# A change to a kernel

A Trainium2 kernel in Tile for eight cores. Each change is traced through the code before it is run; then its result is given, and at the end why.

## The inputs

From the reference program:

~~~python
kernel_name = 'mk_prb_d1_jaxref_r8_953e90'
~~~

The reference program's inputs, by name, type and shape, before any split over the cores:

~~~text
L0_attn_x: bfloat16 [8, 512, 128]
L0_attn_Wq: bfloat16 [128, 128]
L0_attn_bq: bfloat16 [128]
L0_attn_Wk: bfloat16 [128, 128]
L0_attn_bk: bfloat16 [128]
L0_attn_Wv: bfloat16 [128, 128]
L0_attn_bv: bfloat16 [128]
L0_attn_Wpos: bfloat16 [128, 128]
L0_attn_Wf: bfloat16 [128, 128]
L0_attn_bf: bfloat16 [128]
L0_attn_u: bfloat16 [16, 8]
L0_attn_v: bfloat16 [16, 8]
L0_attn_gamma: bfloat16 [128]
L0_attn_beta: bfloat16 [128]
L0_ffn_W13: bfloat16 [8, 128, 688]
L0_ffn_W2: bfloat16 [8, 344, 128]
L0_ffn_Wr: bfloat16 [128, 8]
~~~

## The kernel

This version passes the check below.

~~~python
import math
import ml_dtypes
import numpy as np
from concourse import mybir
BF = mybir.dt.bfloat16
F32 = mybir.dt.float32
A = mybir.AluOpType
AF = mybir.ActivationFunctionType
AX = mybir.AxisListType
S, D, H, HD, E, F = 512, 128, 16, 8, 8, 344
EPS = 1e-5
SCALE = 1.0 / math.sqrt(128.0)
N1 = 2
def input_shard_spec():
    return {"L0_attn_x": (("core_a", "core_b", "hbm"), None, None)}
def _tables():
    w = 1.0 / 10000.0 ** (np.arange(0.0, D, 2.0) / D)
    w2 = np.concatenate([w, w])[:, None]
    m = np.arange(S)[None, :]
    c_tab = np.cos((S - 1 - m) * w2)
    s_tab = np.sin((S - 1 - m) * w2)
    def pe(pos):
        return np.concatenate([np.sin(pos * w[:, None]), np.cos(pos * w[:, None])], 0)
    sel = np.zeros((128, 4, 144))
    for s in range(4):
        for b in range(4):
            h = 4 * b + s
            for c in range(8):
                sel[32 * b + c, s, 8 * h + c] = 1
            sel[32 * b + 8, s, 128 + h] = 1
    keep = np.ones((128, 64))
    keep[127, 48:] = 0
    p = np.arange(128)[:, None]
    c = np.arange(128)[None, :]
    mask_u = (p >= c).astype(np.float32)
    slot = np.concatenate([((p // 8) % 4 == s) for s in range(4)] + [(p // 8 == h) for h in range(16)], 1)
    iota = np.tile(np.arange(8.0), (128, 4))
    parts = dict(
        ident=np.eye(128), slot=slot, iota=iota,
        c0=c_tab[:, :256], s0=s_tab[:, :256], c1=c_tab[:, 256:], s1=s_tab[:, 256:],
        pl=pe(m), pu=pe(m - S), mu=mask_u, keep=keep, sel=sel.reshape(128, -1),
    )
    off, at = {}, 0
    for k, v in parts.items():
        off[k] = (at, at + v.shape[1])
        at += v.shape[1]
    return np.concatenate(list(parts.values()), 1).astype(ml_dtypes.bfloat16), off
def kernel(tc, ins, outs):
    nc = tc.nc
    out = outs[0]
    g = {k.replace("L0_", "").replace("attn_", "").replace("ffn_", ""): v for k, v in ins.items()}
    consts, off = _tables()
    cd = nc.inline_tensor(consts, name="k_consts")
    early = off["c0"][0]
    with tc.sbuf_pool(name="sb", bufs=1) as sb, tc.sbuf_pool(name="wk", bufs=3) as wk, tc.sbuf_pool(
        name="ep", bufs=8
    ) as ep, tc.psum_pool(name="ps", bufs=1) as ps:
        def bank(tag, dt=F32, n=512):
            return ps.tile([128, n], dt, tag=tag, bufs=6 if tag == "sc" else 1, name=tag)
        dmy = sb.tile([128, 2], F32, name="dmy")
        nc.vector.memset(dmy[:], 1.0)
        nc.scalar.activation(out=dmy[:, 1:2], in_=dmy[:, 0:1], func=AF.Sqrt)
        rows = sb.tile([8, 128], BF, name="rows")
        nc.vector.memset(rows[:], 0.0)
        rows2 = sb.tile([2, 128], BF, name="rows2")
        ones = sb.tile([128, 512], BF, name="ones")
        nc.vector.memset(ones[:], 1.0)
        x = sb.tile([128, 4, 128], BF, name="x")
        nc.sync.dma_start(out=x[:], in_=g["x"][0, :, :].rearrange("(p t) d -> p t d", t=4))
        ct = sb.tile([128, consts.shape[1]], BF, name="ct")
        nc.scalar.dma_start(out=ct[:, 0:early], in_=cd[:, 0:early])
        wr = sb.tile([128, 8], BF, name="wr")
        wqkv = sb.tile([128, 3, 128], BF, name="wqkv")
        w13 = sb.tile([128, E, 2 * F], BF, name="w13")
        wpos = sb.tile([128, 128], BF, name="wpos")
        wpv = g["Wpos"].rearrange("(w two) c -> two w c", two=2)
        w2 = sb.tile([128, E, 3, 128], BF, name="w2")
        wf = sb.tile([128, 128], BF, name="wf")
        def row(t, i, n, eng):
            src = g[n]
            src = src[:, :].flatten() if len(src.shape) == 2 else src[:]
            eng.dma_start(out=t[i : i + 1, :], in_=src.rearrange("(a b) -> a b", a=1))
        nc.scalar.dma_start(out=wqkv[:, 0, :], in_=g["Wq"][:, :])
        for i, n in enumerate(("bq", "u", "v", "gamma", "beta")):
            row(rows, i, n, nc.sync)
        nc.scalar.dma_start(out=wr[:], in_=g["Wr"][:, :])
        nc.sync.dma_start(out=wpos[0:64, :], in_=wpv[0, :, :])
        nc.sync.dma_start(out=wpos[64:128, :], in_=wpv[1, :, :])
        nc.sync.dma_start(out=ct[:, early : off["pl"][0]], in_=cd[:, early : off["pl"][0]])
        nc.sync.dma_start(out=w13[:, 0:1, :], in_=g["W13"][0:1, :, :].rearrange("e p f -> p e f"))
        nc.sync.dma_start(out=wqkv[:, 1, :], in_=g["Wk"][:, :])
        nc.sync.dma_start(out=wqkv[:, 2, :], in_=g["Wv"][:, :])
        nc.sync.dma_start(out=w13[:, 1:N1, :], in_=g["W13"][1:N1, :, :].rearrange("e p f -> p e f"))
        for e0, e1 in ((0, N1), (N1, E)):
            for k in range(3):
                n = 128 if k < 2 else 88
                nc.sync.dma_start(
                    out=w2[0:n, e0:e1, k, :],
                    in_=g["W2"][e0:e1, 128 * k : 128 * k + n, :].rearrange("e p d -> p e d"),
                )
            if e0 == 0:
                nc.sync.dma_start(out=ct[:, off["pl"][0] :], in_=cd[:, off["pl"][0] :])
                for i, n in enumerate(("bv", "bf")):
                    row(rows2, i, n, nc.sync)
                nc.sync.dma_start(out=wf[:], in_=g["Wf"][:, :])
        nc.sync.dma_start(out=w13[:, N1:E, :], in_=g["W13"][N1:E, :, :].rearrange("e p f -> p e f"))
        def c_(k):
            return ct[:, off[k][0] : off[k][1]]
        ident = c_("ident")
        slot0 = off["slot"][0]
        pl, pu = c_("pl"), c_("pu")
        muu = c_("mu").bitcast(mybir.dt.uint16)
        va_ = sb.tile([128, 4, 16, 32], BF, name="vaug")
        nc.gpsimd.memset(va_[:], 0.0)
        nc.gpsimd.memset(va_[:, :, :, 8:9], 1.0)
        rp = sb.tile([128, 16, 513], BF, name="rp")
        nc.gpsimd.memset(rp[:, :, 512:513], 0.0)
        zT = sb.tile([128, 513], BF, name="zT")
        nc.gpsimd.memset(zT[:, 512:513], 0.0)
        st = sb.tile([128, 4, 6], F32, name="st")
        mv = sb.tile([128, 4, 2], F32, name="mv")
        for t in range(4):
            nc.vector.bn_stats(st[:, t, :], x[:, t, :])
        for t in range(4):
            nc.vector.bn_aggr(mv[:, t, :], st[:, t, :])
        va = sb.tile([128, 2, 4], F32, name="va")
        nc.vector.tensor_scalar(out=va[:, 0, :], in0=mv[:, :, 1], scalar1=EPS, scalar2=None, op0=A.add)
        nc.vector.tensor_scalar(
            out=va[:, 1, :], in0=mv[:, :, 1], scalar1=1.0 + EPS, scalar2=EPS * EPS, op0=A.mult, op1=A.add
        )
        rstd = sb.tile([128, 2, 4], F32, name="rstd")
        nc.scalar.activation(out=va[:], in_=va[:], func=AF.Sqrt)
        nc.scalar.activation(out=dmy[:, 1:2], in_=va[:, 0, 0:1], func=AF.Silu)
        nc.vector.reciprocal(rstd[:], va[:])
        xn = sb.tile([128, 4, 128], BF, name="xn")
        z = sb.tile([128, 4, 128], BF, name="z")
        for dst, i in ((z, 1), (xn, 0)):
            for t in range(4):
                nc.vector.tensor_scalar(
                    out=dst[:, t, :], in0=x[:, t, :], scalar1=mv[:, t, 0:1], scalar2=rstd[:, i, t : t + 1],
                    op0=A.subtract, op1=A.mult,
                )
        xT = sb.tile([128, 512], BF, name="xT")
        xnT = sb.tile([128, 512], BF, name="xnT")
        def transposed(src, tag):
            p = ps.tile([128, 512], BF, tag=tag, bufs=6 if tag == "sc" else 1, name="tp")
            for t in range(4):
                nc.tensor.transpose(p[:, 128 * t : 128 * t + 128], src[:, t, :], ident)
            return p
        lg = bank("ud")
        def p_logits():
            for t in range(4):
                nc.tensor.matmul(
                    lg[:, 8 * t : 8 * t + 8], lhsT=xT[:, 128 * t : 128 * t + 128], rhs=wr[:], start=True, stop=True
                )
            nc.tensor.matmul(lg[:, 32:40], lhsT=ones[:, 0:128], rhs=wr[:], start=True, stop=True)
        col = sb.tile([128, 8], F32, name="col")
        col2 = sb.tile([128, 2], F32, name="col2")
        betac = sb.tile([128, 1], BF, name="betac")
        wg = sb.tile([128, 3, 128], BF, name="wg")
        bias = sb.tile([128, 2], F32, name="bias")
        tmpb = sb.tile([128, 1], F32, name="tmpb")
        bvt = sb.tile([128, 1], BF, name="bvt")
        dg = sb.tile([128, 3, 128], BF, name="dg")
        wpt = sb.tile([128, 256], BF, name="wpt")
        wps = sb.tile([128, 16, 256], BF, name="wps")
        zb = sb.tile([128, 1], F32, name="zb")
        zb16 = sb.tile([128, 1], BF, name="zb16")
        kb16 = sb.tile([128, 1], BF, name="kb16")
        kb = sb.tile([128, 1], F32, name="kb")
        qu = sb.tile([128, 512], BF, name="qu")
        qv = sb.tile([128, 512], BF, name="qv")
        kmat = sb.tile([128, 512], BF, name="kmat")
        km = sb.tile([128, 4, 512], BF, name="km")
        qss = sb.tile([128, 512], F32, name="qss")
        sdg = sb.tile([128, 64], F32, name="sdg")
        vss = sb.tile([128, 512], BF, name="vss")
        z4 = zT[:, 0:512].rearrange("k (p t) -> k t p", t=4)
        z41 = zT[:, 1:513].rearrange("k (p t) -> k t p", t=4)
        def p_z():
            nc.scalar.activation(
                out=z4, in_=transposed(z, "sc")[:].rearrange("k (t p) -> k t p", t=4), func=AF.Identity, accum_out=zb[:]
            )
            nc.vector.tensor_scalar(out=zb16[:], in0=zb[:], scalar1=-1.0 / S, scalar2=None, op0=A.mult)
        def p_cols():
            cp = ps.tile([128, 8], BF, tag="sc", bufs=6, name="cp")
            nc.tensor.transpose(cp[:], rows[:], ident[0:8, 0:8])
            nc.vector.tensor_copy(out=col[:], in_=cp[:])
            nc.vector.tensor_copy(out=betac[:], in_=col[:, 4:5])
            nc.vector.tensor_scalar(out=wg[:, 0, :], in0=wqkv[:, 0, :], scalar1=col[:, 3:4], scalar2=None, op0=A.mult)
            bp = bank("sc")
            nc.tensor.matmul(bp[:, 0:1], lhsT=wqkv[:, 0, :], rhs=betac[:], start=True, stop=True)
            nc.vector.tensor_tensor(out=tmpb[:], in0=bp[:, 0:1], in1=col[:, 0:1], op=A.add)
            nc.vector.tensor_scalar(out=bias[:, 0:2], in0=col[:, 1:3], scalar1=tmpb[:], scalar2=None, op0=A.add)
        def p_cols2():
            cp = ps.tile([128, 2], BF, tag="sc", bufs=6, name="cp2")
            nc.tensor.transpose(cp[:], rows2[:], ident[0:2, 0:2])
            nc.vector.tensor_copy(out=col2[:], in_=cp[:])
            bp = bank("sc")
            nc.tensor.matmul(bp[:, 1:2], lhsT=wqkv[:, 2, :], rhs=betac[:], start=True, stop=True)
            nc.vector.tensor_tensor(out=bvt[:], in0=bp[:, 1:2], in1=col2[:, 0:1], op=A.add)
            nc.vector.tensor_scalar(out=dg[:, 1, :], in0=ident, scalar1=col2[:, 1:2], scalar2=None, op0=A.mult)
        def p_wpos():
            wp = ps.tile([128, 128], BF, tag="sc", bufs=6, name="wp")
            nc.tensor.transpose(wp[:], wpos[:], ident)
            nc.vector.tensor_copy(out=wpt[:, 0:128], in_=wp[:])
            nc.vector.tensor_scalar(out=wpt[:, 128:192], in0=wp[:, 64:128], scalar1=-1.0, scalar2=None, op0=A.mult)
            nc.vector.tensor_copy(out=wpt[:, 192:256], in_=wp[:, 0:64])
        def p_wps(h):
            nc.gpsimd.tensor_scalar(
                out=wps[:, h, :], in0=wpt[:], scalar1=ct[:, slot0 + 4 + h : slot0 + 5 + h], scalar2=0.0,
                op0=A.mult, op1=A.add,
            )
        def p_q():
            pr = bank("sc")
            nc.tensor.matmul(pr[:], lhsT=wg[:, 0, :], rhs=zT[:, 0:512], start=True, stop=True)
            nc.scalar.activation(out=qv[:], in_=pr[:], func=AF.Identity, bias=bias[:, 1:2])
            nc.scalar.activation(out=qu[:], in_=pr[:], func=AF.Identity, bias=bias[:, 0:1])
        def p_kb():
            nc.vector.tensor_scalar(out=wg[:, 1:3, :], in0=wqkv[:, 1:3, :], scalar1=col[:, 3:4], scalar2=None, op0=A.mult)
            kp = bank("ud")
            nc.tensor.matmul(kp[:, 0:1], lhsT=wg[:, 1, :], rhs=zb16[:], start=True, stop=True)
            nc.vector.tensor_copy(out=kb16[:], in_=kp[:, 0:1])
            nc.vector.tensor_copy(out=kb[:], in_=kb16[:])
        def p_k():
            pr = bank("sc")
            nc.tensor.matmul(pr[:], lhsT=wg[:, 1, :], rhs=zT[:, 0:512], start=True, stop=True)
            nc.scalar.activation(out=kmat[:], in_=pr[:], func=AF.Identity, bias=kb[:])
        def p_km(s):
            nc.gpsimd.tensor_scalar(
                out=km[:, s, :], in0=kmat[:], scalar1=ct[:, slot0 + s : slot0 + s + 1], scalar2=0.0,
                op0=A.mult, op1=A.add,
            )
        def p_v():
            vp = bank("sc")
            for t in range(4):
                nc.tensor.matmul(
                    vp[:, 128 * t : 128 * t + 128], lhsT=zT[:, 128 * t : 128 * t + 128], rhs=wg[:, 2, :],
                    start=True, stop=True,
                )
            nc.scalar.copy(va_[:, :, :, 0:8], vp[:].rearrange("p (t h d) -> p t h d", t=4, d=8))
        def p_sq():
            nc.vector.tensor_scalar(out=dg[:, 0, :], in0=ident, scalar1=bias[:, 0:1], scalar2=None, op0=A.mult)
            nc.vector.tensor_scalar(out=dg[:, 2, :], in0=ident, scalar1=kb[:], scalar2=None, op0=A.mult)
            qs = bank("rv")
            for t in range(4):
                o = qs[:, 128 * t : 128 * t + 128]
                nc.tensor.matmul(o, lhsT=z4[:, t, :], rhs=wg[:, 0, :], start=True, stop=False)
                nc.tensor.matmul(o, lhsT=ones[:, 0:128], rhs=dg[:, 0, :], start=False, stop=True)
            nc.vector.tensor_copy(out=qss[:], in_=qs[:])
        def p_sk():
            ks = bank("rv")
            for t in range(4):
                nc.tensor.matmul(
                    ks[:, 128 * t : 128 * t + 128], lhsT=z41[:, t, :], rhs=wg[:, 1, :], start=True, stop=False
                )
                nc.tensor.matmul(
                    ks[:, 128 * t : 128 * t + 128], lhsT=ones[:, 0:128], rhs=dg[:, 2, :], start=False, stop=True
                )
            nc.vector.tensor_tensor(out=qss[:], in0=ks[:], in1=qss[:], op=A.mult)
            nc.vector.tensor_reduce(
                out=sdg[:], in_=qss[:].rearrange("p (h d) -> p h d", d=8), axis=AX.X, op=A.add
            )
        def p_sv():
            vs = bank("sc")
            for t in range(4):
                nc.tensor.matmul(
                    vs[:, 128 * t : 128 * t + 128], lhsT=z41[:, t, :], rhs=wg[:, 2, :], start=True, stop=True
                )
            nc.vector.tensor_copy(out=vss[:], in_=vs[:])
        def rotate(h, eng):
            tt = wk.tile([128, 2, 2, 256], BF, name="tt")
            for i in range(2):
                r = bank("sc")
                for k in range(2):
                    nc.tensor.matmul(
                        r[:, 256 * k : 256 * k + 256],
                        lhsT=wps[:, h, 128 * k : 128 * k + 128],
                        rhs=qv[:, 256 * i : 256 * i + 256],
                        start=True,
                        stop=True,
                    )
                nc.vector.tensor_tensor(
                    out=tt[:, i].rearrange("p k c -> p (k c)"),
                    in0=r[:],
                    in1=ct[:, off["c0"][0] + 512 * i : off["c0"][0] + 512 * i + 512],
                    op=A.mult,
                )
            eng.tensor_tensor(
                out=rp[:, h, 0:512].rearrange("p (i c) -> p i c", i=2), in0=tt[:, :, 0, :], in1=tt[:, :, 1, :], op=A.add
            )
        xcs = {}
        def scaled(e, tag):
            cb = ps.tile([128, 2, 512], BF, tag=tag, bufs=6 if tag == "sc" else 1, name="cb")
            for k in range(2):
                for t in range(4):
                    nc.tensor.transpose(
                        cb[:, k, 128 * t : 128 * t + 128], cw[:, t, e + k : e + k + 1].to_broadcast([128, 128]), ident
                    )
            xc = sb.tile([128, 2, 512], BF, name=f"xc{e}")
            nc.vector.tensor_tensor(
                out=xc[:], in0=cb[:],
                in1=xnT[:].rearrange("p (a c) -> p a c", a=1).to_broadcast([128, 2, 512]), op=A.mult,
            )
            xcs[e], xcs[e + 1] = xc[:, 0, :], xc[:, 1, :]
        def hidden1(e, f, t0, nt):
            n = 128 if f < 2 else 88
            c0, c1 = 128 * t0, 128 * (t0 + nt)
            h1 = bank("sc")
            nc.tensor.matmul(
                h1[0:n, 0 : c1 - c0], lhsT=w13[:, e, 128 * f : 128 * f + n], rhs=xnT[:, c0:c1], start=True, stop=True
            )
            sl = wk.tile([128, 512], BF, name="sl", bufs=4)
            nc.scalar.activation(out=sl[0:n, 0 : c1 - c0], in_=h1[0:n, 0 : c1 - c0], func=AF.Silu)
            return sl
        def hidden3(e, f, t0, nt, sl, copy=False):
            n = 128 if f < 2 else 88
            c0, c1 = 128 * t0, 128 * (t0 + nt)
            cn = c1 - c0
            h3 = bank("sc")
            nc.tensor.matmul(
                h3[0:n, 0:cn], lhsT=w13[:, e, F + 128 * f : F + 128 * f + n], rhs=xcs[e][:, c0:c1],
                start=True, stop=True,
            )
            hh = wk.tile([128, 512], BF, name="hh", bufs=4)
            if copy:
                h3s = wk.tile([128, 512], BF, name="h3s")
                nc.scalar.copy(h3s[0:n, 0:cn], h3[0:n, 0:cn])
                h3 = h3s
            nc.vector.tensor_tensor(out=hh[0:n, 0:cn], in0=h3[0:n, 0:cn], in1=sl[0:n, 0:cn], op=A.mult)
            return hh
        def ffn(e0, e1, y, between, depth=2, halves=0):
            todo = [(e, f, 0, 4) for e in range(e0, e1 - halves) for f in range(3)]
            for t0 in (0, 2) if halves else ():
                todo += [(e, f, t0, 2) for e in range(e1 - halves, e1) for f in range(3)]
            put = []
            for i, (e, f, t0, nt) in enumerate(todo):
                put += [(i, t) for t in range(t0, t0 + nt)]
            def where(t):
                return (y[t // 2], t % 2) if halves else (y, t)
            ends = {}
            for i, t in put:
                k = t // 2 if halves else 0
                ends.setdefault(k, [(i, t), None])[1] = (i, t)
            hs = {}
            for i in range(len(todo) + depth):
                if i < len(todo):
                    hs[i] = hidden3(*todo[i], hidden1(*todo[i]))
                j = i - depth
                if j >= 0:
                    e, f, t0, nt = todo[j]
                    n = 128 if f < 2 else 88
                    hh = hs.pop(j)
                    for t in range(t0, t0 + nt):
                        yb_, k = where(t)
                        first, last = ends[t // 2 if halves else 0]
                        nc.tensor.matmul(
                            yb_[:, 128 * k : 128 * k + 128],
                            lhsT=hh[0:n, 128 * (t - t0) : 128 * (t - t0) + 128],
                            rhs=w2[0:n, e, f, :],
                            start=(j, t) == first,
                            stop=(j, t) == last,
                            skip_group_check=True,
                        )
                for fn in between.get(i, ()):
                    fn()
        cw = sb.tile([128, 4, 8], BF, name="cw")
        def p_route():
            swr = sb.tile([128, 8], F32, name="swr")
            nc.vector.tensor_copy(out=swr[:], in_=lg[:, 32:40])
            ms = sb.tile([128, 4, 8], F32, name="ms")
            nc.vector.tensor_tensor(
                out=ms[:],
                in0=mv[:, :, 0:1].to_broadcast([128, 4, 8]),
                in1=swr[:].rearrange("p (a e) -> p a e", a=1).to_broadcast([128, 4, 8]),
                op=A.mult,
            )
            lc = sb.tile([128, 4, 8], F32, name="lc")
            nc.vector.tensor_tensor(
                out=lc[:], in0=lg[:, 0:32].rearrange("p (t e) -> p t e", t=4), in1=ms[:], op=A.subtract
            )
            mx = sb.tile([128, 4, 8], F32, name="mx")
            mi = sb.tile([128, 4, 8], mybir.dt.uint32, name="mi")
            for t in range(4):
                nc.vector.max(mx[:, t, :], lc[:, t, :])
            for t in range(4):
                nc.vector.max_index(mi[:, t, :], mx[:, t, :], lc[:, t, :])
            dl = sb.tile([128, 4], F32, name="dl")
            nc.vector.tensor_tensor(out=dl[:], in0=mx[:, :, 0], in1=mx[:, :, 1], op=A.subtract)
            nc.vector.tensor_tensor(out=dl[:], in0=dl[:], in1=rstd[:, 0, :], op=A.mult)
            th = sb.tile([128, 4], F32, name="th")
            nc.scalar.activation(out=th[:], in_=dl[:], func=AF.Tanh, scale=0.5)
            mif = sb.tile([128, 4, 2], F32, name="mif")
            nc.vector.tensor_copy(out=mif[:], in_=mi[:, :, 0:2])
            cwp = sb.tile([128, 2, 4, 8], F32, name="cwp")
            for k in range(2):
                nc.vector.tensor_tensor(
                    out=cwp[:, k],
                    in0=c_("iota").rearrange("p (t e) -> p t e", t=4),
                    in1=mif[:, :, k : k + 1].to_broadcast([128, 4, 8]),
                    op=A.is_equal,
                )
            w12 = sb.tile([128, 4, 2], F32, name="w12")
            nc.vector.tensor_scalar(out=w12[:, :, 0], in0=th[:], scalar1=0.5, scalar2=0.5, op0=A.mult, op1=A.add)
            nc.vector.tensor_scalar(out=w12[:, :, 1], in0=th[:], scalar1=-0.5, scalar2=0.5, op0=A.mult, op1=A.add)
            for k in range(2):
                nc.vector.tensor_tensor(
                    out=cwp[:, k], in0=cwp[:, k], in1=w12[:, :, k : k + 1].to_broadcast([128, 4, 8]), op=A.mult
                )
            nc.vector.tensor_tensor(out=cw[:], in0=cwp[:, 0], in1=cwp[:, 1], op=A.add)
        def rot_half(h, i, tt, tag):
            r = bank(tag)
            for k in range(2):
                nc.tensor.matmul(
                    r[:, 256 * k : 256 * k + 256],
                    lhsT=wps[:, h, 128 * k : 128 * k + 128],
                    rhs=qv[:, 256 * i : 256 * i + 256],
                    start=True,
                    stop=True,
                )
            nc.vector.tensor_tensor(
                out=tt[:, i].rearrange("p k c -> p (k c)"),
                in0=r[:],
                in1=ct[:, off["c0"][0] + 512 * i : off["c0"][0] + 512 * i + 512],
                op=A.mult,
            )
        avs, es = [], {}
        def values(s):
            av = bank("rv")
            for J in range(4):
                for B in range(4):
                    nc.tensor.matmul(
                        av[32 * B : 32 * B + 32, :],
                        lhsT=va_[:, J, 4 * B + s, :],
                        rhs=es[4 * s + J][:, B, :],
                        start=J == 0,
                        stop=J == 3,
                        tile_position=(0, 32 * B),
                        skip_group_check=True,
                    )
            a = sb.tile([128, 512], BF, name=f"avs{s}")
            nc.vector.tensor_copy(out=a[:], in_=av[:])
            avs.append(a)
        def quad(n, fills):
            s, J = divmod(n, 4)
            scs = []
            ud = bank("ud")
            ee = ep.tile([128, 4, 512], BF, name="ee")
            es[n] = ee
            c0 = max(0, 128 * J - 1)
            c1 = 128 * J + 127
            lo = 1 if J == 0 else 0
            ks = slice(128 * J, 128 * J + 128)
            tt = wk.tile([128, 2, 2, 256], BF, name="tt") if s < 3 else None
            hr = 4 * J + s + 1
            place = {} if s == 3 else {-1: 0, 3: 1}
            if s in (1, 2) and J == 1:
                place = {0: 0, 3: 1}
            if -1 in place:
                rot_half(hr, 0, tt, "sc" if n == 0 else "rv")
            for B in range(4):
                nc.tensor.matmul(
                    ud[:, 128 * B + lo : 128 * B + 128], lhsT=pu[:, ks],
                    rhs=rp[:, 4 * B + s, 128 * J + lo : 128 * J + 128],
                    start=True, stop=True, skip_group_check=True,
                )
            for B in range(4):
                h = 4 * B + s
                sc = bank("sc")
                scs.append(sc)
                if J:
                    nc.tensor.matmul(
                        sc[:, 0:c0], lhsT=pu[:, ks], rhs=rp[:, h, 1 : 128 * J],
                        start=True, stop=False, skip_group_check=True,
                    )
                nc.tensor.matmul(
                    sc[:, c0:512], lhsT=pl[:, ks], rhs=rp[:, h, c0:512],
                    start=J == 0, stop=False, skip_group_check=True,
                )
                nc.vector.copy_predicated(sc[:, c0:c1], muu[:, lo:128], ud[:, 128 * B + lo : 128 * B + 128])
                if B in fills:
                    fills[B]()
                if B in place:
                    rot_half(hr, place[B], tt, "sc" if place[B] else "rv")
            if s < 3:
                (nc.vector if J == 3 else nc.gpsimd).tensor_tensor(
                    out=rp[:, hr, 0:512].rearrange("p (i c) -> p i c", i=2),
                    in0=tt[:, :, 0, :], in1=tt[:, :, 1, :], op=A.add,
                )
            if s and J == 0:
                values(s - 1)
            for B in range(4):
                nc.tensor.matmul(
                    scs[B][:],
                    lhsT=km[32 * B : 32 * B + 32, s, ks],
                    rhs=qu[32 * B : 32 * B + 32, :],
                    start=False,
                    stop=True,
                    tile_position=(32 * B, 0),
                    skip_group_check=True,
                )
            for B in range(4):
                nc.scalar.activation(out=ee[:, B, :], in_=scs[B][:], func=AF.Exp, scale=SCALE)
            nc.gpsimd.affine_select(
                out=ee[:, :, c0:c1], in_=ee[:, :, c0:c1], pattern=[[0, 4], [-1, 128 - lo]],
                compare_op=A.not_equal, fill=0.0, base=-lo, channel_multiplier=1,
            )
        w = sb.tile([128, 4, 16], BF, name="w")
        wv = sb.tile([128, 4, 144], BF, name="wv")
        def p_w():
            nc.scalar.activation(out=w[:].rearrange("p t h -> p (t h)"), in_=sdg[:], func=AF.Exp, scale=SCALE)
            nc.vector.tensor_tensor(
                out=wv[:, :, 128:144], in0=w[:], in1=c_("keep").rearrange("p (t h) -> p t h", t=4), op=A.mult
            )
            nc.vector.tensor_tensor(
                out=wv[:, :, 0:128].rearrange("p t (h d) -> p t h d", d=8),
                in0=vss[:].rearrange("p (t h d) -> p t h d", t=4, d=8),
                in1=wv[:, :, 128:144].rearrange("p t (h a) -> p t h a", a=1).to_broadcast([128, 4, 16, 8]),
                op=A.mult,
            )
        at = sb.tile([128, 4, 128], BF, name="at")
        aT = sb.tile([128, 512], BF, name="aT")
        yb = sb.tile([128, 512], F32, name="yb")
        mines = [sb.tile([128, 256], BF, name=f"mine{i}") for i in range(2)]
        everys = [sb.tile([128, 8, 256], BF, name=f"every{i}") for i in range(2)]
        def p_tk(i):
            tk = bank("rv")
            for k in range(2):
                t = 2 * i + k
                o = tk[:, 144 * k : 144 * k + 144]
                nc.tensor.matmul(o, lhsT=ident, rhs=wv[:, t, :], start=True, stop=False)
                for s in range(4):
                    nc.tensor.matmul(
                        o,
                        lhsT=avs[s][:].rearrange("k (p t) -> k t p", t=4)[:, t, :],
                        rhs=ct[:, off["sel"][0] + 144 * s : off["sel"][0] + 144 * s + 144],
                        start=False,
                        stop=s == 3,
                    )
            tkv = tk[:, 0:288].rearrange("p (t c) -> p t c", t=2)
            rc = sb.tile([128, 2, 16], F32, name=f"rc{i}")
            nc.vector.reciprocal(rc[:], tkv[:, :, 128:144])
            nc.vector.tensor_tensor(
                out=at[:, 2 * i : 2 * i + 2, :].rearrange("p t (h d) -> p t h d", d=8),
                in0=tkv[:, :, 0:128].rearrange("p t (h d) -> p t h d", d=8),
                in1=rc[:].rearrange("p t (h a) -> p t h a", a=1).to_broadcast([128, 2, 16, 8]),
                op=A.mult,
            )
        def p_aT():
            nc.vector.tensor_copy(out=aT[:], in_=transposed(at, "rv")[:])
        def p_out():
            fo = bank("rv")
            for t in range(4):
                o = fo[:, 128 * t : 128 * t + 128]
                nc.tensor.matmul(o, lhsT=aT[:, 128 * t : 128 * t + 128], rhs=wf[:], start=True, stop=True)
            nc.vector.tensor_tensor(out=yb[:], in0=fo[:], in1=ya[:], op=A.add)
        with tc.manual_schedule(engines={mybir.EngineType.PE, mybir.EngineType.Pool}):
            wu = bank("rv")
            for i in range(7):
                nc.tensor.matmul(wu[:], lhsT=ones[:, 0:128], rhs=ones[:], start=True, stop=True)
            nc.scalar.copy(xT[:], transposed(x, "sc")[:])
            p_z()
            nc.vector.tensor_copy(out=xnT[:], in_=transposed(xn, "sc")[:])
            p_cols()
            p_wpos()
            p_wps(0)
            p_logits()
            p_q()
            p_kb()
            p_route()
            rotate(0, nc.vector)
            for h in (4, 8, 12):
                p_wps(h)
            first = [(e, f) for e in range(N1) for f in range(3)]
            sls, hhs = {}, {}
            def g1(i):
                sls[i] = hidden1(*first[i], 0, 4)
            def g3(i):
                hhs[i] = hidden3(*first[i], 0, 4, sls.pop(i), copy=True)
            def gy(i):
                e, f = first[i]
                n = 128 if f < 2 else 88
                hh = hhs.pop(i)
                for t in range(4):
                    nc.tensor.matmul(
                        yp[:, 128 * t : 128 * t + 128], lhsT=hh[0:n, 128 * t : 128 * t + 128], rhs=w2[0:n, e, f, :],
                        start=i == 0 and t == 0, stop=False, skip_group_check=True,
                    )
            g1(0)
            p_k()
            g1(1)
            rotate(4, nc.gpsimd)
            g1(2)
            p_km(0)
            p_wps(1)
            p_wps(5)
            scaled(0, "rv")
            yp = bank("rv")
            g3(0)
            rotate(8, nc.gpsimd)
            g3(1)
            g3(2)
            gy(0)
            g1(3)
            g3(3)
            rotate(12, nc.vector)
            gy(1)
            g1(4)
            g3(4)
            gy(2)
            p_v()
            g1(5)
            nc.scalar.activation(out=dmy[0:88, 1:2], in_=sls[5][0:88, 0:1], func=AF.Exp)
            g3(5)
            gy(3)
            p_cols2()
            ya = sb.tile([128, 512], F32, name="ya")
            def p_ya():
                for t in range(4):
                    o = yp[:, 128 * t : 128 * t + 128]
                    for lhsT, rhs in (
                        (ident, x[:, t, :]),
                        (ones[:, 0:128], dg[:, 1, :]),
                        (bvt[:].to_broadcast([128, 128]), wf[:]),
                    ):
                        nc.tensor.matmul(
                            o, lhsT=lhsT, rhs=rhs, start=False, stop=False, skip_group_check=True
                        )
                nc.scalar.copy(ya[:], yp[:])
            fills = {
                0: {0: lambda: gy(4), 1: lambda: gy(5), 2: p_ya},
                12: {},
                13: {1: p_sq},
                14: {1: p_sk},
                15: {1: lambda: scaled(N1, "rv")},
            }
            for n in range(16):
                if n < 10:
                    p_wps(4 * ((n + 2) % 4) + (n + 2) // 4 + 1)
                if n in (1, 5, 9):
                    p_km(n // 4 + 1)
                quad(n, fills.get(n, {}))
            ys = [bank("ud"), bank("sc")]
            ffn(
                N1, E, ys,
                {
                    0: [p_sv],
                    1: [lambda: scaled(N1 + 2, "rv"), p_w, lambda: values(3)],
                    4: [lambda: p_tk(0)],
                    6: [lambda: p_tk(1)],
                    7: [lambda: scaled(N1 + 4, "rv")],
                    8: [p_aT],
                    10: [p_out],
                },
                halves=2,
            )
        with tc.collective(
            replica_groups=[list(range(8))], shared_outs=[e[:] for e in everys], sems=2
        ) as cc:
            for i in range(2):
                nc.vector.tensor_tensor(
                    out=mines[i][:], in0=ys[i][:, 0:256], in1=yb[:, 256 * i : 256 * i + 256], op=A.add
                )
                cc.remote_dma_broadcast_einops(
                    everys[i][:], mines[i][:], remote_sem=cc.sems[i], repeat="R p f -> S p R f"
                )
            for i in range(2):
                cc.wait_inc(cc.sems[i], 16, acquire=[everys[i][:]])
                for k in range(2):
                    (nc.sync if k else nc.scalar).dma_start(
                        out=out[4 * k : 4 * k + 4, :, :].rearrange("r (p t) d -> p r t d", t=4)[:, :, 2 * i : 2 * i + 2, :],
                        in_=everys[i][:, 4 * k : 4 * k + 4, :].rearrange("p r (t d) -> p r t d", t=2),
                    )
~~~

## The check

Each version is built for the chip and then run in the instruction-level simulator with its race detector on. The run must end, and the outputs must be finite and agree with the reference within bounds. A version can fail by a data race, a semaphore race, a deadlock, NaN or inf, wrong values, a read of memory that it has not written, or a refusal by the build. The simulator fills memory that was never written with NaN and refuses most reads of bytes that still belong to an earlier tile. Tile gives a tile its slot at its first write; tiles of one tag take their slots in the order in which the code first writes them, while other ready work may be reordered; a deadlock over slots is found when the kernel is built.

## Change 1, to the kernel above

~~~diff
--- before.py
+++ after.py
@@ -1,7 +1,7 @@
 import math
 import ml_dtypes
 import numpy as np
-from concourse import mybir
+from concourse import bass, mybir
 BF = mybir.dt.bfloat16
 F32 = mybir.dt.float32
 A = mybir.AluOpType
@@ -10,6 +10,7 @@
 S, D, H, HD, E, F = 512, 128, 16, 8, 8, 344
 EPS = 1e-5
 SCALE = 1.0 / math.sqrt(128.0)
+LO, HI = 1e-26, 1e26
 N1 = 2
 def input_shard_spec():
     return {"L0_attn_x": (("core_a", "core_b", "hbm"), None, None)}
@@ -329,7 +330,7 @@
                 h3 = h3s
             nc.vector.tensor_tensor(out=hh[0:n, 0:cn], in0=h3[0:n, 0:cn], in1=sl[0:n, 0:cn], op=A.mult)
             return hh
-        def ffn(e0, e1, y, between, depth=2, halves=0):
+        def ffn(e0, e1, y, between, depth=2, halves=0, start=0, upto=None, hs=None):
             todo = [(e, f, 0, 4) for e in range(e0, e1 - halves) for f in range(3)]
             for t0 in (0, 2) if halves else ():
                 todo += [(e, f, t0, 2) for e in range(e1 - halves, e1) for f in range(3)]
@@ -342,8 +343,8 @@
             for i, t in put:
                 k = t // 2 if halves else 0
                 ends.setdefault(k, [(i, t), None])[1] = (i, t)
-            hs = {}
-            for i in range(len(todo) + depth):
+            hs = {} if hs is None else hs
+            for i in range(start, len(todo) + depth if upto is None else upto):
                 if i < len(todo):
                     hs[i] = hidden3(*todo[i], hidden1(*todo[i]))
                 j = i - depth
@@ -364,6 +365,7 @@
                         )
                 for fn in between.get(i, ()):
                     fn()
+            return hs
         cw = sb.tile([128, 4, 8], BF, name="cw")
         def p_route():
             swr = sb.tile([128, 8], F32, name="swr")
@@ -520,6 +522,9 @@
             )
         at = sb.tile([128, 4, 128], BF, name="at")
         aT = sb.tile([128, 512], BF, name="aT")
+        ok = sb.tile([128, 4, 16], BF, name="ok")
+        cnt = sb.tile([1, 1], F32, name="cnt")
+        flag = sb.tile([1, 1], mybir.dt.int32, name="flag")
         yb = sb.tile([128, 512], F32, name="yb")
         mines = [sb.tile([128, 256], BF, name=f"mine{i}") for i in range(2)]
         everys = [sb.tile([128, 8, 256], BF, name=f"every{i}") for i in range(2)]
@@ -538,6 +543,12 @@
                         stop=s == 3,
                     )
             tkv = tk[:, 0:288].rearrange("p (t c) -> p t c", t=2)
+            sums = tkv[:, :, 128:144]
+            low = sb.tile([128, 2, 16], F32, name=f"low{i}")
+            nc.vector.tensor_scalar(out=low[:], in0=sums, scalar1=LO, scalar2=None, op0=A.is_ge)
+            nc.vector.scalar_tensor_tensor(
+                out=ok[:, 2 * i : 2 * i + 2, :], in0=sums, scalar=HI, in1=low[:], op0=A.is_le, op1=A.mult
+            )
             rc = sb.tile([128, 2, 16], F32, name=f"rc{i}")
             nc.vector.reciprocal(rc[:], tkv[:, :, 128:144])
             nc.vector.tensor_tensor(
@@ -546,6 +557,13 @@
                 in1=rc[:].rearrange("p t (h a) -> p t h a", a=1).to_broadcast([128, 2, 16, 8]),
                 op=A.mult,
             )
+        def p_flag():
+            fp = bank("rv")
+            nc.tensor.matmul(
+                fp[0:1, 0:64], lhsT=ones[:, 0:1], rhs=ok[:].rearrange("p t h -> p (t h)"), start=True, stop=True
+            )
+            nc.vector.tensor_reduce(out=cnt[:], in_=fp[0:1, 0:64], axis=AX.X, op=A.min)
+            nc.vector.tensor_scalar(out=flag[:], in0=cnt[:], scalar1=127.5, scalar2=None, op0=A.is_lt)
         def p_aT():
             nc.vector.tensor_copy(out=aT[:], in_=transposed(at, "rv")[:])
         def p_out():
@@ -554,6 +572,67 @@
                 o = fo[:, 128 * t : 128 * t + 128]
                 nc.tensor.matmul(o, lhsT=aT[:, 128 * t : 128 * t + 128], rhs=wf[:], start=True, stop=True)
             nc.vector.tensor_tensor(out=yb[:], in0=fo[:], in1=ya[:], op=A.add)
+        def exact():
+            with tc.For_i(0, 16, 1) as h:
+                qm = wk.tile([128, 512], BF, name="qm", bufs=1)
+                nc.vector.tensor_scalar(
+                    out=qm[:], in0=qu[:], scalar1=ct[:, bass.ds(h + (slot0 + 4), 1)], scalar2=None, op0=A.mult
+                )
+                rh = wk.tile([128, 513], BF, name="rh", bufs=1)
+                nc.vector.tensor_copy(out=rh[:], in_=rp[:, bass.ds(h, 1), :].rearrange("p a c -> p (a c)"))
+                vh = wk.tile([128, 4, 8], BF, name="vh", bufs=1)
+                nc.vector.tensor_copy(
+                    out=vh[:], in_=va_[:, :, bass.ds(h, 1), 0:8].rearrange("p t a d -> p t (a d)")
+                )
+                oh = wk.tile([128, 4, 8], BF, name="oh", bufs=1)
+                q4 = qm[:].rearrange("k (p t) -> k t p", t=4)
+                l4 = rh[:, 0:512].rearrange("k (p t) -> k t p", t=4)
+                u4 = rh[:, 1:513].rearrange("k (p t) -> k t p", t=4)
+                for t in range(4):
+                    best = None
+                    for lhsT, rhs, op, base, sign in (
+                        (l4, pl, A.is_ge, t, 1),
+                        (u4, pu, A.is_ge, t + 2, -1),
+                        (None, None, A.is_equal, t + 1, 1),
+                    ):
+                        sp = bank("sc")
+                        nc.tensor.matmul(sp[:], lhsT=q4[:, t, :], rhs=kmat[:], start=True, stop=lhsT is None)
+                        if lhsT is not None:
+                            nc.tensor.matmul(sp[:], lhsT=lhsT[:, t, :], rhs=rhs, start=False, stop=True)
+                        sx = wk.tile([128, 512], F32, name="sx", bufs=1)
+                        nc.vector.tensor_copy(out=sx[:], in_=sp[:])
+                        sm = wk.tile([128, 512], F32, name="sm", bufs=2)
+                        nc.gpsimd.affine_select(
+                            out=sm[:], in_=sx[:], pattern=[[-sign, 512]], compare_op=op, fill=-3.0e38,
+                            base=sign * base, channel_multiplier=4 * sign,
+                        )
+                        if best is not None:
+                            nc.vector.tensor_tensor(out=sm[:], in0=sm[:], in1=best[:], op=A.max)
+                        best = sm
+                    top = wk.tile([128, 1], F32, name="top", bufs=1)
+                    nc.vector.tensor_reduce(out=top[:], in_=best[:], axis=AX.X, op=A.max)
+                    nc.vector.tensor_scalar(
+                        out=best[:], in0=best[:], scalar1=top[:], scalar2=None, op0=A.subtract
+                    )
+                    eb = wk.tile([128, 512], BF, name="eb", bufs=1)
+                    den = wk.tile([128, 1], F32, name="den", bufs=1)
+                    nc.scalar.activation(out=eb[:], in_=best[:], func=AF.Exp, scale=SCALE, accum_out=den[:])
+                    nc.vector.reciprocal(den[:], den[:])
+                    ebv = eb[:].rearrange("p (t c) -> p t c", t=4)
+                    ebT = wk.tile([128, 512], BF, name="ebT", bufs=1)
+                    nc.vector.tensor_copy(out=ebT[:], in_=transposed(ebv, "rv")[:])
+                    vo = bank("rv")
+                    for J in range(4):
+                        nc.tensor.matmul(
+                            vo[:, 0:8], lhsT=ebT[:, 128 * J : 128 * J + 128], rhs=vh[:, J, :],
+                            start=J == 0, stop=J == 3,
+                        )
+                    nc.vector.tensor_scalar(
+                        out=oh[:, t, :], in0=vo[:, 0:8], scalar1=den[:], scalar2=None, op0=A.mult
+                    )
+                nc.vector.tensor_copy(out=at[:, :, bass.ds(h * 8, 8)], in_=oh[:])
+            p_aT()
+            p_out()
         with tc.manual_schedule(engines={mybir.EngineType.PE, mybir.EngineType.Pool}):
             wu = bank("rv")
             for i in range(7):
@@ -641,19 +720,25 @@
                     p_km(n // 4 + 1)
                 quad(n, fills.get(n, {}))
             ys = [bank("ud"), bank("sc")]
-            ffn(
+            carry = ffn(
                 N1, E, ys,
                 {
                     0: [p_sv],
                     1: [lambda: scaled(N1 + 2, "rv"), p_w, lambda: values(3)],
                     4: [lambda: p_tk(0)],
                     6: [lambda: p_tk(1)],
-                    7: [lambda: scaled(N1 + 4, "rv")],
+                    7: [p_flag, lambda: scaled(N1 + 4, "rv")],
                     8: [p_aT],
                     10: [p_out],
                 },
                 halves=2,
-            )
+                upto=3 * (E - N1 - 2) + 1,
+            )
+        bad = nc.values_load(flag[0:1, 0:1], min_val=0, max_val=1)
+        with tc.If(bad == 1, preferred_fallthrough_block=False):
+            exact()
+        with tc.manual_schedule(engines={mybir.EngineType.PE}):
+            ffn(N1, E, ys, {}, halves=2, start=3 * (E - N1 - 2) + 1, hs=carry)
         with tc.collective(
             replica_groups=[list(range(8))], shared_outs=[e[:] for e in everys], sems=2
         ) as cc:
~~~

### Trace

1. The diff, in order.
   - Import of `bass`; constants `LO, HI`.
   - `ffn` gains `start`, `upto`, `hs`, and returns `hs`.
   - New tiles `ok` [128,4,16] BF, `cnt` [1,1] F32, `flag` [1,1] int32.
   - `p_tk` adds `low{i}` and writes `ok` from the row sums in PSUM tag `rv`.
   - `p_flag` does a matmul into an `rv` bank, then a min and a compare into `flag`.
   - `exact()` is a 16-trip `For_i` that recomputes `at`, then calls `p_aT` and `p_out`. It uses tags `sc` and `rv` and new `wk` tags qm, rh, vh, oh, sx, sm, top, eb, den, ebT.
   - The last `ffn` is cut at `upto=3*(E-N1-2)+1`, followed by `values_load`, `tc.If`, and a resumed `ffn` under a second `manual_schedule`.

2. Does the cut lose or repeat work? `todo` holds e=2..5, f=0..2: 12 full entries, then 6 half entries for t0=0 and 6 for t0=2, so 24. `upto` is 3*4+1 = 13, so the first call runs i=0..12. Trip i=0 makes hs[0]; trip 7 makes hs[7] and consumes j=5; trip 12 makes hs[12] and consumes j=10. Left over are hs[11] and hs[12]. The second call begins at 13, makes hs[13], consumes j=11, and ends at i=25 with j=23. `ends` is rebuilt from the same arguments, so `first` and `last` keep their values. Every callback key (0..10) is below 13. Nothing is lost.

3. Is the operand of i=12 present? It is (6,0,0,2) and needs `xcs[6]`, set by `scaled(N1 + 4, "rv")` at key 7. It is written five trips earlier.

4. Do two `hh` tiles held across the branch starve a slot? `hh` has `bufs=4` and `exact` allocates neither `hh` nor `sl`. The resumed call adds hs[13], three live at once, then drops j=11. It fits.

5. PSUM: 6 `sc` + `ud` + `rv` = 8 banks. `ys[0]` holds `ud` and `ys[1]` holds one `sc` bank, both with open accumulation from j=0. Could `exact` clear their bits? The Trainium skill's PSUM page says a `first_mm` matmul clears only the 2 KiB bank holding its output. `exact` opens groups in other `sc` banks and in `rv`; `ud` is not named there. The remaining five `sc` slots serve one `sp` at a time, each freed by `nc.vector.tensor_copy(out=sx[:], in_=sp[:])`. The partial sums survive.

6. The single `rv` slot. In the first call the order is tk(0), tk(1), `fp`, `cb`, the transpose, `fo`. Each has its reader coded before the next allocation: `fp` is read by the `tensor_reduce` into `cnt`. In `exact`, the transpose of `ebv` is copied to `ebT` before `vo`, which is read by the `oh` write before the next t. No cycle.

7. The new guard's operands. `scalar_tensor_tensor` has one PSUM tensor (`sums`) and one SBUF tensor (`low`), both [128,2,16], which keeps to one PSUM input. `ok` is written whole: t 0..1 by i=0, t 2..3 by i=1, both before `p_flag` at key 7. The matmul gives [1,64] from `ones[:, 0:1]` and `ok` as [128,64]. All good rows give 128; one bad row gives at most 127, so 127.5 separates them. `flag` gets exactly 0 or 1 and `values_load` bounds it to [0,1]. `cnt` and `flag` are each written whole before they are read.

8. Would ordinary data take the branch? Each sum adds unnormalised exponentials plus the superdiagonal term `w`. Only p=127, t=3 has `keep`=0, and that row still has its other 511 terms from `avs`. Sums between 1e-26 and 1e26 mean scaled scores inside about ±60 with this many terms. The base passes on this path, so `bad` is most likely 0; the path must be right in either case.

9. The exact path, row i=4p+t. First mask: t + 4p - m ≥ 0 keeps m ≤ i with `l4` (row i) and `pl`. Second: -(t+2) - 4p + m ≥ 0 keeps m ≥ i+2 with `u4` (row i+1) and `pu`. Third: t+1+4p-m = 0 keeps m=i+1 with no position term, as the base clears through zeros in `rp` and its own diagonal. At t=3, p=127, i=511: the second mask keeps nothing, and its `rp` column 512 was set by the memset. The max of the three is a complete score row, since unselected values are -3.0e38.

10. Is `sm` with `bufs=2` enough? The first fills slot 0, the second slot 1 and reads slot 0. The third needs slot 0, whose last reader was the second's max. At the next t, slot 0 holds the last `best` until Exp reads it, while slot 1 is free. `best` is rewritten in place by the subtraction, with finite results: the third mask or the first always keeps an entry. `den` is at least about 1, so no infinity.

11. Values: `ebT` block J is [key, query]; `vh[:, J, :]` is key 128J+p because `p_v` writes natural order from `zT`. `oh` gets all four t before the copy into `at`, and sixteen trips at `h * 8` cover columns 0..127. `p_out` then rewrites `yb` from `fo` and the unchanged `ya`.

12. Dynamic slices: h reaches 15, so `slot0+4+h` ends at slot0+19, inside the 20 slot columns; `rp` and `va_` index up to 15. Pointer scalars from `ct` are bf16, a dtype the Vector engine reads as a scalar. The Trainium skill does not say whether a register-held offset is accepted on a pointer scalar; that remains a build risk.

13. Space: new `wk` tiles are about 1024+1026+64+64+2048+4096+1024+1024 bytes, near 10.4 KB, against a total around 150 KB before. Ample.

14. Ordering across the branch: engine order and semaphores there are Tile's; `yb` is rewritten only inside the If and read by `mines` afterwards. The second `manual_schedule` names only PE, and nothing in the resumed `ffn` uses Pool. The collective stays outside the branch, so every core reaches it whatever its own flag.

15. Weighing: no fault on the printed lines. The riskiest new access is the open `ys` accumulation and carried `hh` held across `tc.If`; it is closed by separate banks and by `hs=carry` with `start` equal to `upto`. What remains is a build refusal over register-offset operands or `values_load`. The forecast is a pass.

Verdict before the run: it passes the check (chance of passing: 73 in 100).

### Result

The version deadlocked.

~~~text
concourse.bass_interp.DeadlockException: Deadlock detected!
Tile sc_1472 (needed by I-1452, BassTileConditionalBlock from kernel.py::738) is waiting for a slot of tag 'sc' (without tag= or offset=, a tile's tag is its name) of pool 'ps' (bufs=6); only 1 of that tag's slots is held (by sc_1188), but this control-flow block can't start until as many are free as its body uses.
If the tiles on a line above must be live at the same time, raise bufs= for their tag or give some of them another tag.
Core 0, ins I-1680, InstMatmult from kernel.py::311 deadlocked waiting for instruction I-1636, InstMatmult from kernel.py::599 to start in instruction I-1680
Core 0, ins I-1682, InstActivation from kernel.py::315 deadlocked waiting for instruction I-1680, InstMatmult from kernel.py::311 to complete in instruction I-1682
Core 0, ins I-1682, InstActivation from kernel.py::315 deadlocked waiting for instruction I-1636, InstMatmult from kernel.py::599 to start in instruction I-1682
Core 0, ins I-1684, InstMatmult from kernel.py::322 deadlocked waiting for instruction I-1680, InstMatmult from kernel.py::311 to start in instruction I-1684
Core 0, ins I-1686, InstTensorTensor from kernel.py::331 deadlocked waiting for instruction I-1684, InstMatmult from kernel.py::322 to complete in instruction I-1686
Core 0, ins I-1686, InstTensorTensor from kernel.py::331 deadlocked waiting for instruction I-1682, InstActivation from kernel.py::315 to complete in instruction I-1686
Core 0, ins I-1686, InstTensorTensor from kernel.py::331 deadlocked waiting for instruction I-1680, InstMatmult from kernel.py::311 to start in instruction I-1686
Core 0, ins I-1687, InstMatmult from kernel.py::358 deadlocked waiting for instruction I-1684, InstMatmult from kernel.py::322 to start in instruction I-1687
Core 0, ins I-1688, InstMatmult from kernel.py::358 deadlocked waiting for instruction I-1687, InstMatmult from kernel.py::358 to start in instruction I-1688
[cut]
~~~

## Trying a fix

The first line says that tile `sc_1472`, needed by the conditional block I-1452, waits for a slot of tag `sc`. Only `sc_1188` holds one, but the block must have free all the slots its body uses. `sc_1188` is likely `ys[1]`: its accumulation opens at j=0 and ends in the resumed `ffn`, after the If. The body of `exact` writes 4 x 3 = 12 tiles through `sp = bank("sc")`, so it likely claims all six slots, while five are free. That line set the fault off; freeing each `sp` early does not lower the claim. The printed lines after the first name instructions queued behind the block, and the message is cut. A repair must keep the body off `sc`. `rv` is free after `p_out` and the body uses it already, while `ud` is held by `ys[0]`.

~~~diff
--- before.py
+++ after.py
@@ -596,5 +596,5 @@
                         (None, None, A.is_equal, t + 1, 1),
                     ):
-                        sp = bank("sc")
+                        sp = bank("rv")
                         nc.tensor.matmul(sp[:], lhsT=q4[:, t, :], rhs=kmat[:], start=True, stop=lhsT is None)
                         if lhsT is not None:
~~~

The body then uses only `rv`, whose last earlier tile `fo` is read by `p_out` before the If, so neither `ys` bank stands in its way. The single `rv` slot passes through three `sp`, the transpose and `vo`; each is copied out before the next is written, so no cycle arises. PSUM stays at eight banks. What remains is a second fault behind the deadlock, in the branch, the loop or the carried `hh` tiles; none is seen. Chance of passing: 82 in 100.

The patched version passed the check.

The run confirms that the cycle is gone; it does not show whether `bad` was 1, and the patched version was not run on a chip. The patch cures the fault for the check and gives up overlap among `sp` tiles. "must keep the body off `sc`" is too strong: one `sp` tile rewritten per t would use four slots, untested. Of the lines "after the first", the second is advice on `bufs=`.

## Why change 1 failed

By the message, a control-flow block starts only when as many slots of a tag are free as its whole body uses. The base also keeps `ys[1]` in an `sc` slot. There the `hidden1` and `hidden3` tiles take the other five one at a time, and no control-flow block claims the tag.

On a chip. The build stops while the instructions are being ordered, so no program exists and nothing reaches a chip.

The trace in hindsight. Step 5 failed: "The remaining five `sc` slots serve one `sp` at a time". It counted the held slot correctly, then assumed that slots are granted tile by tile inside a `tc.If`, as in straight code. Step 15 named the right place, `ys` held across `tc.If`, but closed it with bank separation, which answers the accumulation bits and not slot supply.

Step 8 has a small miscount: row 511 keeps m from 0 to 511, which is 512 terms, not 511. Step 6's order leaves out the `cb` of `scaled(N1 + 2, "rv")` and the `av` of `values(3)`, which take `rv` before tk(0); both are read before it, so there is still no cycle there. Step 9 is wrong that the base clears the entry m=i+1 through zeros in `rp`: it zeroes it in `ee` with `nc.gpsimd.affine_select` and adds the term back through `w`; the mask arithmetic of that step holds.

Step 12's open risk, a register-held offset on a pointer scalar, also stands in the patched version, which the build accepted.

To carry over. When the body of a control-flow block allocates from a tag of which any tile stays live until after the block, compare the slots the whole body uses with those free at its entry, not with those it needs at one moment.
